# A change to a kernel

A Trainium2 kernel in raw Bass. Each change is traced through the code before it is run; then its result is given, and at the end why.

## The inputs

The reference program's inputs, by name, type and shape:

~~~text
L0_attn_X: float32 [8, 512, 128]
L0_attn_W_KQV: float32 [384, 128]
L0_attn_W_O: float32 [128, 128]
L0_ffn_norm_scale: float32 [128]
L0_ffn_gate_w: float32 [128, 8]
L0_ffn_gate_b: float32 [8]
L0_ffn_mlp1_w: float32 [8, 128, 512]
L0_ffn_mlp1_b: float32 [8, 512]
L0_ffn_mlp2_w: float32 [8, 256, 128]
L0_ffn_mlp2_b: float32 [8, 128]
~~~

## The kernel

This version passes the check below. Parts that the changes do not touch are left out, as marked.

~~~python
from contextlib import ExitStack
import numpy as np
import concourse.bass as bass
from concourse import mybir
F32 = mybir.dt.float32
BF16 = mybir.dt.bfloat16
I32 = mybir.dt.int32
U32 = mybir.dt.uint32
ALU = mybir.AluOpType
ACT = mybir.ActivationFunctionType
AX = mybir.AxisListType
P = 128
B, S, D = 8, 512, 128
H, DH = 16, 8
E, I = 8, 256
NQ = S // P
NT = B * NQ
HG = 4
NG = H // HG
HALF = H // 2
VC = 16
LIMIT, ALPHA, EPS, THETA = 7.0, 1.702, 1e-5, 10000.0
MASKED = -1e30
K_PART = (0, 0, 0, 1, 1, 2)
Q_PART = (0, 1, 2, 0, 1, 0)
MROW = 96
PT_AT = (0, 640, 1024, 512)
PT_COLS = 1280
UNITS = 5
GLU_AT = 5
STEPS = UNITS * H // 2
W1_AT, W2_AT, B2_AT, B1_AT = 0, 2 * I, 2 * I + 2 * D, 2 * I + 2 * D + D // 2
W_COLS = B1_AT + 8
GLU_B, LIN_LO, LIN_HI, LIN_B = (B1_AT + 2 * n for n in range(4))
NF = (B * S * 2) // P + E
LAG = 3
XBUF, FBUF, HBUF, WBUF = 3, 3, LAG, LAG + 1
MASKED_BY_PE = (0, 6, 7)
SELECTS = 3
def every_512(head):
    return bass.AP(tensor=head.tensor, offset=head.offset, ap=[head.ap[0], [512, 3], [1, P]])
def timeline():
    at = {i: [[] for _ in range(STEPS)] for i in range(-2, B + 2)}
    def put(i, k, name, which):
        at[i + k // STEPS][k % STEPS].append((name, which))
    for b in range(B):
        i = b - 2
        q0 = 11 if i >= 0 else 1
        if b >= 2:
            put(i, q0 - 3, "xq", b)
        for c in range(4):
            put(i, q0 + c, "Q", (b, c))
        for name, k in (("sum", 4), ("hi", 5), ("rest", 7), ("mid", 8), ("low", 10), ("parts", 11)):
            put(i, q0 + k, name, b)
        put(i, 25 if i >= 0 else q0 + 12, "stack", (b, 0))
        put(i, 39 if i >= 0 else q0 + 13, "stack", (b, 1))
        for f in range(2):
            k = 20 * (f + 1)
            put(b - 1, k, "msplit", (b, f))
            put(b - 1, k + 2, "mT", (b, f))
            put(b - 1, k + 2, "mout", (b, f))
            put(b - 1, k + 4, "min", (b, f))
        put(b, 5, "xv", b)
        put(b, 7, "V", b)
        for j in range(H // 2):
            if b not in MASKED_BY_PE:
                put(b, 5 * j + 5, "sel", (b, j))
        for g in range(NG):
            for kt in range(NQ):
                put(b, 10 * g + 12 + kt, "pv", (b, g, kt))
            put(b, 10 * g + 16, "oc", (b, g))
            put(b, 10 * g + 18, "OT", (b, g))
        put(b, 50, "AT", b)
        put(b, 52, "WO", b)
    put(-2, 5, "logits", 0)
    put(-2, 6, "rank", 0)
    put(-2, 6, "route", 0)
    put(-2, 8, "wload", 0)
    put(-2, 13, "rowt", 0)
    put(-2, 14, "e2", 0)
    put(-2, 15, "weigh", 0)
    put(-2, 20, "bias", 0)
    put(-1, 30, "bload", 0)
    for n in range(2 * NT):
        put(-1 if n < SCATTER_FIRST else 0, n if n < SCATTER_FIRST else (n - SCATTER_FIRST), "scatter", n)
    for n in range(NF + LAG):
        i, k = 1 + n // SLOTS, (n % SLOTS) * STEPS // SLOTS
        if n < NF:
            put(i, k - 3, "xload", n)
            put(i, k - 1, "wcopy", n)
            put(i, k + 2, "H", n)
            put(i, k + 3, "tanh", n)
            put(i, k + 3, "lift", n)
            put(i, k + GLU_AT, "glu", n)
        put(i, k, "F", n)
        if n >= LAG:
            put(i, k + 1, "yout", n)
    for c in range(B):
        i, k = (6, 10 * c) if c < 4 else (7, 9 * (c - 4))
        for r in range(2 * NQ):
            put(i, k + r, "gather", (c, r))
        put(i, k + 8, "cload", c)
        for m, d in enumerate((9, 10, 11, 12, 14)):
            put(i, k + d, "mix", (c, m))
        put(i, k + 13, "mtanh", c)
        late = (8 - i) * STEPS + 13 if c == B - 1 else k + 8
        put(i, late, "sload", c)
        late = late + 1 if c == B - 1 else k + 15
        put(i, late, "mix", (c, 5))
        put(i, late + 1, "mix", (c, 6))
        put(i, late + 2, "out", c)
    return at
SLOTS = 15
SCATTER_FIRST = 28
TIMELINE = timeline()
RING = ("Q", "V", "F", "H", "OT", "mT", "AT", "WO")
MIX = 7
def ordinals():
    nth, count, ring = {}, {}, []
    for i, steps in TIMELINE.items():
        for step in steps:
            for name, which in step:
                count[name] = count.get(name, 0) + 1
                nth[name, which] = count[name]
                if name in RING:
                    ring.append((name, which))
    return nth, ring
NTH, RING_USERS = ordinals()
RING_AT = {user: n for n, user in enumerate(RING_USERS)}
def steps():
    for i, ks in TIMELINE.items():
        for k, events in enumerate(ks):
            yield i, k, events
def atleast(eng, sem, n):
    if n > 0:
        eng.wait_ge(sem, n)
def build(nc, x_h, wq_h, wv_h, wo_h, cos_h, sin_h, scale_h, gate_w_h, gate_b_h, w1_h, b1_h, w2_h, b2_h, out_h):
    ctx = ExitStack()
    with ctx:
        def sb(name, shape, dt=F32):
            return ctx.enter_context(nc.sbuf_tensor(name, shape, dt))
        def sem(name):
            return ctx.enter_context(nc.semaphore(name))
        xall = sb("xall", [P, NT, D])
        weights = sb("weights", [P, E, W_COLS])
        chosen = xall[:, :, :].rearrange("p t d -> p (t d)")[:, 0:WBUF * W_COLS].rearrange("p (n c) -> p n c", n=WBUF)
        w1, b1 = weights[:, :, W1_AT:W1_AT + 2 * I], weights[:, :, B1_AT:B1_AT + 4]
        b2 = weights[:, :, B2_AT:B1_AT].bitcast(BF16)
# ... lines 149 to 159 left out
        xp = sb("xp", [P, S])
        xs = sb("xs", [P, XBUF, D])
        slot = sb("slot", [P, FBUF, 2 * P])
        glu, lin, tanh_g = (sb(n, [P, HBUF, I]) for n in ("glu", "lin", "tanh_g"))
        hid = lin
        rowmax = sb("rowmax", [P, NQ, H])
# ... lines 166 to 182 left out
        bank = ctx.enter_context(nc.psum_tensor("bank", [P, 8, 512], F32))
        ST_BANK, S_BANK, PV_BANK, RING_BANK = (0, 1), (2, 3), 4, (5, 6, 7)
        LOGIT_BANK, RANK_BANK = S_BANK
        X_AT, Y_AT = slice(0, P), slice(P, 2 * P)
        NE = NT * E
        lg, oh1, oh2, sc1, sc2, posb = (t[:, n, :] for t in (glu, lin, tanh_g) for n in range(2))
        tot, inc, cmpj = (actsT[:, 0:NE], actsT[:, NE:2 * NE], acts[:, 0:NE])
        cbf = acts[:, NE:NE + NE // 2].bitcast(BF16)
        small = slot[:, :, :].rearrange("p a b -> p (a b)")
        desc, jot, onef, v1, v2, nte, cn, e2, p1, idf = (small[:, NT * n:NT * (n + 1)] for n in range(10))
        desc = desc[:, 0:E]
# ... lines 194 to 198 left out
        def cbuf(n):
            return xall[:, NQ * n:NQ * (n + 1), :]
        y_in = [[cbuf(0), cbuf(1)], [cbuf(2), cbuf(3)]]
        x_c, xn_c, s_c, t_c = cbuf(4), cbuf(5), cbuf(6), cbuf(7)
        def dram(name, shape, dt=F32):
            return nc.dram_tensor(name, shape, dt).ap()
        xnT_d = dram("xnT_d", (P, B * S))
        xn_d = dram("xn_d", (B * S, D))
        s_d = dram("s_d", (B * S, D))
        sorted_d = dram("sorted_d", (NF * P, D))
        y_d = dram("y_d", (NF * P, D))
        parts_d = dram("parts_d", (2, 2, 3, DH, H * S), BF16)
        m_d = dram("m_d", (2, 3, HALF * S), BF16)
        b2_d = dram("b2_d", (3, E * D), BF16)
        small_in, big_in = sem("small_in"), sem("big_in")
        ident_made, consts_made, stacks_made = sem("ident_made"), sem("consts_made"), sem("stacks_made")
        zeroed, zero_rows, xn_out, xnT_out, bias_out, bias_in = (sem(n) for n in (
            "zeroed", "zero_rows", "xn_out", "xnT_out", "bias_out", "bias_in"))
        scattered, routed, rows_scaled, weights_made, weights_chosen = (sem(n) for n in (
            "scattered", "routed", "rows_scaled", "weights_made", "weights_chosen"))
        x_in = [sem(f"x_in{n}") for n in range(B)]
        r_dve, sq_done, xnT_copied, e2_done = sem("r_dve"), sem("sq_done"), sem("xnT_copied"), sem("e2_done")
        xnT_ready, logits_ready, ranks_ready = sem("xnT_ready"), sem("logits_ready"), sem("ranks_ready")
        rows_ready = sem("rows_ready")
        st_ready, exp_done, s_ready, max_done = (sem(n) for n in ("st_ready", "exp_done", "s_ready", "max_done"))
        selected, pv_done, o_copied, acts_done = (sem(n) for n in ("selected", "pv_done", "o_copied", "acts_done"))
        recip_done, pv_zeroed = sem("recip_done"), sem("pv_zeroed")
        split_done, m_written = sem("split_done"), [sem(f"m_written{n}") for n in range(2)]
        m_in = [sem(f"m_in{n}") for n in range(2)]
        stack_in = [[sem(f"stack{par}_in{half}") for half in range(2)] for par in range(2)]
        xq_in, xv_in = sem("xq_in"), sem("xv_in")
        roped, qk_sum, hi_done, rest_done, mid_done, low_done, parts_out = (sem(n) for n in (
            "roped", "qk_sum", "hi_done", "rest_done", "mid_done", "low_done", "parts_out"))
        ready = {n: sem(f"{n}_ready") for n in RING}
        mT_copied, v_copied, aT_copied, s_copied, s_out = (sem(n) for n in (
            "mT_copied", "v_copied", "aT_copied", "s_copied", "s_out"))
        xs_in = [sem(f"xs_in{n}") for n in range(XBUF)]
        y_out = [sem(f"y_out{n}") for n in range(FBUF)]
        slot_copied, halves_read, tanh_done, prod_done, hid_done, lin_biased = (sem(n) for n in (
            "slot_copied", "halves_read", "tanh_done", "prod_done", "hid_done", "lin_biased"))
        c_in, s_in, mix_step, mix_tanh, out_done = (sem(n) for n in ("c_in", "s_in", "mix_step", "mix_tanh", "out_done"))
        gathered = [sem("gathered0"), sem("gathered1")]
        reader = {"Q": (roped, 1), "V": (v_copied, 1), "F": (slot_copied, 1), "H": (halves_read, 2),
                  "OT": (acts_done, 1), "mT": (mT_copied, 1), "AT": (aT_copied, 1), "WO": (s_copied, 1)}
        def ring_bank(user):
            return bank[:, RING_BANK[RING_AT[user] % 3], :]
        def st_units(b, k):
            return b * STEPS + k + 1
        block = ctx.enter_context(nc.Block())
        @block.sync
        def _(sp):
            x_rows = x_h.rearrange("(b t p) d -> b p t d", p=P, t=NQ)
            xn_rows = xn_d.rearrange("(b t p) d -> b p t d", p=P, t=NQ)
            s_rows = s_d.rearrange("(b t p) d -> b p t d", p=P, t=NQ)
            out_rows = out_h.rearrange("(b t p) d -> b p t d", p=P, t=NQ)
            for b in range(B):
                sp.dma_start(xall[:, NQ * b:NQ * (b + 1), :], x_rows[b]).then_inc(x_in[b], 16)
            for dst, src in ((wq[:, :], wq_h), (scale[:, :], scale_h), (gate[:, :], gate_w_h), (cos[:, :], cos_h),
                             (sin[:, :], sin_h),
                             (gate_b[:, :], gate_b_h.partition_broadcast(P).rearrange("p a e -> p (a e)")),
                             (wv[:, :], wv_h), (wo[:, :], wo_h), (b1, b1_h.rearrange("p (e n) -> p e n", e=E)), (b2_raw[:, :], b2_h)):
                sp.dma_start(dst, src).then_inc(small_in, 16)
            for b in range(B):
                sp.wait_ge(rows_ready, NQ * (b + 1))
                sp.dma_start(xn_rows[b], xall[:, NQ * b:NQ * (b + 1), :]).then_inc(xn_out, 16)
            for b in range(B):
# ... lines 265 to 270 left out
            for i, k, events in steps():
                for name, a in events:
                    if name == "xv":
                        if a == 0:
                            sp.wait_ge(xnT_out, 16 * B)
                        sp.wait_ge(ready["Q"], NTH["Q", (min(a + 1, B - 1), 3)])
                        sp.dma_start(xp[:, :], xnT_d[:, a * S:(a + 1) * S]).then_inc(xv_in, 16)
                    elif name == "xq":
                        sp.wait_ge(ready["V"], NTH["V", a - 2])
                        sp.dma_start(xp[:, :], xnT_d[:, a * S:(a + 1) * S]).then_inc(xq_in, 16)
                    elif name == "mout":
# ... lines 282 to 297 left out
                    elif name == "stack":
# ... lines 299 to 302 left out
                        else:
                            sp.wait_ge(st_ready, st_units(b - 2, STEPS // 2 * (half + 1) - 1))
                        src, h0 = parts_d[b % 2], half * HALF
                        loads = [(qs, 0, 0, 0, 3), (qs, 24, 0, 0, 2), (qs, 40, 0, 0, 1)]
                        loads += [(ks, DH * r, 1, part, 1) for r, part in enumerate(K_PART)]
                        assert len(loads) == STACK_LOADS
                        for t, row, qk_at, lo, n in loads:
                            sp.dma_start(t[b % 2][row:row + DH * n, h0:h0 + HALF, :],
                                         src[qk_at, lo:lo + n, :, h0 * S:(h0 + HALF) * S].rearrange("c d x -> (c d) x")
                                         ).then_inc(stack_in[b % 2][half], 16)
                    elif name == "wload":
                        sp.dma_start(w1, w1_h.rearrange("p (e n) -> p e n", e=E)).then_inc(big_in, 16)
                        sp.dma_start(weights[:, :, W2_AT:W2_AT + 2 * D], w2_h.rearrange("p (e n) -> p e n", e=E)).then_inc(big_in, 16)
                    elif name == "bload":
# ... lines 317 to 320 left out
                        sp.dma_start(b2[0:3, :, :], b2_d.rearrange("c (e n) -> c e n", e=E)).then_inc(bias_in, 16)
                    elif name == "xload":
                        if a == 0:
                            sp.wait_ge(scattered, 16 * 2 * NT)
                        atleast(sp, ready["F"], a - XBUF + 1)
                        sp.dma_start(xs[:, a % XBUF, :], sorted_d[a * P:(a + 1) * P, :]).then_inc(xs_in[a % XBUF], 16)
                    elif name == "yout":
                        sp.wait_ge(slot_copied, a + 1)
                        sp.dma_start(y_d[(a - LAG) * P:(a - LAG + 1) * P, :], slot[:, a % FBUF, Y_AT]).then_inc(y_out[a % FBUF], 16)
                    elif name == "WO":
                        sp.wait_ge(s_copied, a + 1)
# ... lines 332 to 344 left out
            sp.wait_ge(xn_out, 16 * B)
            for s in range(FBUF):
                sp.wait_ge(y_out[s], 16 * NF // FBUF)
        @block.gpsimd
        def _(pool):
            n_made = [0]
            def made(ins):
                n_made[0] += 1
                ins.then_inc(consts_made, 1)
                return n_made[0]
# ... lines 355 to 371 left out
            made(nc.gpsimd.tensor_copy(identb[:, :], ident[:, :]))
            made(nc.gpsimd.iota(desc, pattern=[[-1, E]], base=E, channel_multiplier=0, allow_small_or_imprecise_dtypes=True))
            made(nc.gpsimd.iota(jot, pattern=[[P, NT]], base=0, channel_multiplier=0, allow_small_or_imprecise_dtypes=True))
            made(nc.gpsimd.iota(tio, pattern=[[1, NF]], base=0, channel_multiplier=0, allow_small_or_imprecise_dtypes=True))
            made(nc.gpsimd.memset(onef, 1.0))
            assert n_made[0] == CONSTS
# ... lines 378 to 387 left out
            for i, k, events in steps():
                for name, a in events:
# ... lines 390 to 404 left out
                    elif name == "low":
                        pool.wait_ge(mid_done, NTH["mid", a])
                        nc.gpsimd.tensor_tensor(parts[:, :, 2, :], qk[:, :, :], parts[:, :, 1, :], ALU.subtract).then_inc(low_done, 1)
                    elif name == "lift":
                        pool.wait_ge(halves_read, 2 * (a + 1))
                        for c in range(2):
                            at = slice(P * c, P * (c + 1))
                            nc.gpsimd.tensor_scalar(lin[:, a % HBUF, at], lin[:, a % HBUF, at],
                                                    chosen[:, a % WBUF, LIN_B + c:LIN_B + c + 1], None,
                                                    ALU.add).then_inc(lin_biased, 1)
                        pool.wait_ge(lin_biased, 2 * (a + 1))
                        nc.gpsimd.tensor_tensor(lin[:, a % HBUF, :], lin[:, a % HBUF, :], glu[:, a % HBUF, :],
                                                ALU.mult).then_inc(prod_done, 1)
                    elif name == "scatter":
# ... lines 419 to 426 left out
                    elif name == "gather":
                        c, r = a
                        if c == 0 and r == 0:
                            pool.wait_ge(scattered, 16 * 2 * NT)
                            for s in range(FBUF):
                                pool.wait_ge(y_out[s], 16 * NF // FBUF)
                        if r == 0 and c >= 2:
                            pool.wait_ge(mix_step, MIX * (c - 1))
# ... lines 435 to 440 left out
        def _(act):
# ... lines 442 to 449 left out
            def exponentials(b, k):
# ... lines 451 to 458 left out
                pt = probs[:, g % 2, :, :]
                src = bank[:, ST_BANK[k % 2], :]
                if u == 4:
                    dst = pt[:, h0:h0 + 2, PT_AT[2]:PT_AT[2] + 256]
                    src = src.rearrange("p (h q) -> p h q", h=2)
                else:
                    lo = 512 * (u % 2)
                    dst = pt[:, h0 + u // 2, lo:lo + 512]
                nc.scalar.activation(dst, src, ACT.Exp, scale=float(DH) ** -0.5).then_inc(exp_done, 1)
            for i, k, events in steps():
                if 0 <= i < B:
                    exponentials(i, k)
                for name, a in events:
                    if name == "oc":
                        b, g = a
                        act.wait_ge(pv_done, NTH["pv", (b, g, NQ - 1)])
                        atleast(act, ready["OT"], NTH["oc", a] - 1)
                        nc.scalar.copy(o_sb[:, :], bank[:, PV_BANK, :]).then_inc(o_copied, 1)
                    elif name == "V":
                        act.wait_ge(ready["V"], NTH["V", a])
                        if a == 0:
                            act.wait_ge(stacks_made, STACK_SETS)
                        else:
                            act.wait_ge(pv_done, NTH["pv", (a - 1, NG - 1, NQ - 1)])
                        nc.scalar.copy(vs[:, :, :, 0:DH], ring_bank((name, a)).rearrange("p (k h d) -> p k h d", k=NQ, h=H)
                                       ).then_inc(v_copied, 1)
                    elif name == "mT":
                        b, f = a
                        act.wait_ge(ready["mT"], NTH["mT", a])
                        atleast(act, m_written[f], 16 * b)
                        nc.scalar.copy(mT[:, f, :], ring_bank((name, a))[0:3 * HALF, 0:256].bitcast(BF16)).then_inc(mT_copied, 1)
                    elif name == "hi":
                        act.wait_ge(qk_sum, NTH["sum", a])
# ... lines 492 to 499 left out
                    elif name == "AT":
                        act.wait_ge(ready["AT"], NTH["AT", a])
                        atleast(act, ready["WO"], a)
                        nc.scalar.copy(actsT[:, :], ring_bank((name, a))).then_inc(aT_copied, 1)
                    elif name == "WO":
                        act.wait_ge(ready["WO"], NTH["WO", a])
                        nc.scalar.copy(s_sb[:, :], ring_bank((name, a))).then_inc(s_copied, 1)
                    elif name == "wcopy":
                        if a == 0:
# ... lines 509 to 511 left out
                            act.wait_ge(scattered, 16 * 2 * NT)
                        if a >= WBUF:
                            act.wait_ge(ready["F"], a)
                        e = act.value_load(expert[0:1, a:a + 1], min_val=0, max_val=E - 1)
                        src = weights[:, :, :].rearrange("p e n -> p (e n)")[:, bass.ds(e * W_COLS, W_COLS)]
                        nc.scalar.copy(chosen[:, a % WBUF, :], src).then_inc(weights_chosen, 1)
                    elif name == "F":
                        act.wait_ge(ready["F"], a + 1)
                        if a - FBUF >= LAG:
                            act.wait_ge(y_out[a % FBUF], 16 * youts(a - FBUF))
                        cols = slot_columns(a)
                        nc.scalar.copy(slot[:, a % FBUF, cols], ring_bank((name, a))[:, cols]).then_inc(slot_copied, 1)
                    elif name == "tanh":
                        act.wait_ge(halves_read, 2 * a + 1)
                        atleast(act, hid_done, a - HBUF + 1)
                        nc.scalar.activation(tanh_g[:, a % HBUF, :], glu[:, a % HBUF, :], ACT.Tanh, scale=ALPHA / 2).then_inc(tanh_done, 1)
                    elif name == "mtanh":
                        act.wait_ge(mix_step, MIX * a + 4)
                        nc.scalar.activation(y_in[a % 2][1], y_in[a % 2][0], ACT.Tanh, scale=0.5).then_inc(mix_tanh, 1)
        @block.vector
        def _(dve):
            n_r = [0]
            def link(ins):
                n_r[0] += 1
                ins.then_inc(r_dve, 1)
                dve.wait_ge(r_dve, n_r[0])
# ... lines 538 to 548 left out
            def rsqrt(dst, n_act):
                dve.wait_ge(sq_done, n_act)
                link(v.reciprocal(dst, sq[:, :]))
                link(v.tensor_tensor(rt[:, :], dst, dst, ALU.mult))
                link(v.tensor_tensor(rt[:, :], rt[:, :], va[:, :], ALU.mult))
                link(v.tensor_scalar(rt[:, :], rt[:, :], -0.5, 1.5, ALU.mult, ALU.add))
                link(v.tensor_tensor(dst, dst, rt[:, :], ALU.mult))
# ... lines 556 to 568 left out
            def te(ap):
                return ap.rearrange("p (t e) -> p t e", e=E)
            def et(ap):
                return ap.rearrange("p (e t) -> p e t", e=E)
            def over_e(ap):
                return ap.unsqueeze(2).to_broadcast([P, NT, E])
            def over_t(ap):
                return ap.unsqueeze(1).to_broadcast([P, NT, E])
            def top(vm, oh):
                link(v.tensor_reduce(vm, te(lg), AX.X, ALU.max))
                link(v.tensor_tensor(te(sc1), te(lg), over_e(vm), ALU.is_ge))
                link(v.tensor_tensor(te(sc1), te(sc1), over_t(desc), ALU.mult))
                link(v.tensor_reduce(idf, te(sc1), AX.X, ALU.max))
                link(v.tensor_tensor(te(oh), over_t(desc), over_e(idf), ALU.is_equal))
# ... lines 583 to 617 left out
            def row_maxima(b, k):
                u, j = k % UNITS, k // UNITS
                hd = 2 * j + u // 2
                dve.wait_ge(s_ready, st_units(b, k))
                src = bank[:, S_BANK[k % 2], :]
                if u == 4:
                    ins = v.tensor_reduce(rowmax[:, 1, 2 * j:2 * j + 2], src.rearrange("p (h k) -> p h k", h=2), AX.X, ALU.max)
                elif u % 2 == 0:
                    ins = v.tensor_reduce(rowmax[:, 3, hd:hd + 1], src, AX.X, ALU.max)
                else:
                    v.tensor_reduce(rowmax[:, 2, hd:hd + 1], src[:, 0:384], AX.X, ALU.max)
                    ins = v.tensor_reduce(rowmax[:, 0, hd:hd + 1], src[:, 384:512], AX.X, ALU.max)
                ins.then_inc(max_done, 1)
            for i, k, events in steps():
                if -1 <= i < B - 1:
                    row_maxima(i + 1, k)
                for name, a in events:
                    if name == "msplit":
                        b, f = a
                        done = 4 * (NTH["msplit", a] - 1)
                        dve.wait_ge(max_done, st_units(b, STEPS // 2 * (f + 1) - 1))
                        if b > 0:
                            dve.wait_ge(ready["mT"], NTH["mT", (b - 1, f)])
                        mx = rowmax[:, :, f * HALF:(f + 1) * HALF]
                        nm = msplit[:, f, :, :, :]
# ... lines 643 to 649 left out
                    elif name == "route":
                        route()
                    elif name == "rowt":
                        dve.wait_ge(xn_out, 16 * B)
                        dve.wait_ge(xnT_ready, B)
                        for t in range(NT):
                            v.tensor_scalar(xall[:, t, :], xall[:, t, :], rr[:, t:t + 1], None, ALU.mult).then_inc(rows_scaled, 1)
                    elif name == "weigh":
                        dve.wait_ge(e2_done, 1)
                        link(v.tensor_scalar(p1, e2, 1.0, None, ALU.add))
                        link(v.reciprocal(p1, p1))
                        link(v.tensor_scalar(wts[:, 0, :], p1, 0.5, None, ALU.mult))
                        link(v.tensor_tensor(wts[:, 1, :], wts[:, 0, :], e2, ALU.mult))
                    elif name == "bias":
                        dve.wait_ge(big_in, 32)
                        v.tensor_scalar(w1, w1, scale[:, 0:1], None, ALU.mult)
                        lin_b = b1[:, :, 2:4]
                        v.tensor_scalar(weights[:, :, LIN_HI:LIN_HI + 2], lin_b, -1.0, LIMIT, ALU.mult, ALU.add)
                        link(v.tensor_scalar(weights[:, :, LIN_B:LIN_B + 2], lin_b, 1.0, None, ALU.add))
                        link(v.tensor_scalar(weights[:, :, LIN_LO:LIN_LO + 2], lin_b, -1.0, -LIMIT, ALU.mult, ALU.add))
                        link(v.tensor_scalar(b2_raw[:, :], b2_raw[:, :], 2.0, None, ALU.mult))
                        link(v.tensor_copy(b2_parts[:, 0, :], b2_raw[:, :]))
                        link(v.tensor_tensor(b2_raw[:, :], b2_raw[:, :], b2_parts[:, 0, :], ALU.subtract))
                        link(v.tensor_copy(b2_parts[:, 1, :], b2_raw[:, :]))
                        v.tensor_tensor(b2_parts[:, 2, :], b2_raw[:, :], b2_parts[:, 1, :], ALU.subtract).then_inc(weights_made, 1)
                    elif name == "Q":
                        b, c = a
                        dve.wait_ge(ready["Q"], NTH["Q", a])
                        if c == 0:
                            atleast(dve, low_done, b)
                        dst, tab = ((qk, cos), (qk_sin, sin))[c % 2]
                        v.tensor_tensor(dst[:, c // 2, :], ring_bank((name, a)), tab[:, :], ALU.mult).then_inc(roped, 1)
                    elif name == "H":
                        src = ring_bank((name, a))
                        w = chosen[:, a % WBUF, :]
                        dve.wait_ge(ready["H"], a + 1)
                        for c in range(2):
                            ins = v.tensor_scalar(glu[:, a % HBUF, P * c:P * (c + 1)], src[:, P * c:P * (c + 1)],
                                                  w[:, GLU_B + c:GLU_B + c + 1], LIMIT, ALU.add, ALU.min)
                        ins.then_inc(halves_read, 1)
                        for c in range(2):
                            ins = v.tensor_scalar(lin[:, a % HBUF, P * c:P * (c + 1)], src[:, I + P * c:I + P * (c + 1)],
                                                  w[:, LIN_LO + c:LIN_LO + c + 1], w[:, LIN_HI + c:LIN_HI + c + 1],
                                                  ALU.max, ALU.min)
                        ins.then_inc(halves_read, 1)
                    elif name == "glu":
                        dve.wait_ge(tanh_done, a + 1)
                        dve.wait_ge(prod_done, a + 1)
                        v.scalar_tensor_tensor(hid[:, a % HBUF, :], tanh_g[:, a % HBUF, :], 1.0, lin[:, a % HBUF, :],
                                               ALU.add, ALU.mult).then_inc(hid_done, 1)
                    elif name == "OT":
                        b, g = a
                        dve.wait_ge(ready["OT"], NTH["OT", a])
                        o4 = ring_bank((name, a)).rearrange("p (t c r) -> p t c r", t=NQ, c=HG)
                        v.reciprocal(recip[:, :, :], o4[:, :, :, DH]).then_inc(recip_done, 1)
                        dve.wait_ge(recip_done, NTH["OT", a])
                        atleast(dve, s_out, 16 * b)
                        dst = acts[:, :].rearrange("p (t g c d) -> p t g c d", t=NQ, g=NG, c=HG)[:, :, g, :, :]
                        v.tensor_tensor(dst, o4[:, :, :, 0:DH], recip[:, :, :].unsqueeze(3).to_broadcast([P, NQ, HG, DH]),
                                        ALU.mult).then_inc(acts_done, 1)
                    elif name == "mix":
                        c, m = a
                        y1, y2 = y_in[c % 2]
                        if m in (0, 1):
                            wt = wts[:, m, NQ * c:NQ * (c + 1)].unsqueeze(2).to_broadcast([P, NQ, D])
                            dve.wait_ge(gathered[c % 2], 16 * 2 * NQ * (c // 2 + 1))
                            ins = v.tensor_tensor((y1, y2)[m], (y1, y2)[m], wt, ALU.mult)
                        else:
                            dve.wait_ge(mix_step, MIX * c + m)
                        if m == 2:
                            ins = v.tensor_tensor(y1, y1, y2, ALU.add)
                        elif m == 3:
                            dve.wait_ge(c_in, 32 * (c + 1))
# ... lines 723 to 732 left out
                        ins.then_inc(mix_step, 1)
        @block.tensor
        def _(pe):
            pe.wait_ge(ident_made, 2)
            for b in range(B):
# ... lines 738 to 740 left out
                for t in range(NQ):
                    ins = nc.tensor.transpose(bank[:, b % 4, P * t:P * (t + 1)], xall[:, NQ * b + t, :], ident[:, :])
                ins.then_inc(xnT_ready, 1)
            def score_keys_by_queries(b, k):
                u, j, par = k % UNITS, k // UNITS, b % 2
                ha, hb = 2 * j, 2 * j + 1
                if k in (0, STEPS // 2):
                    pe.wait_ge(m_in[k // (STEPS // 2)], 16 * (b + 1))
                atleast(pe, exp_done, st_units(b, k) - 2)
                out = bank[:, ST_BANK[k % 2], :]
# ... lines 751 to 753 left out
                for n, (h, kt, col) in enumerate(todo):
                    w = S - P * kt
                    ins = nc.tensor.matmul(out[:, col:col + w], ks[par][:, h, P * kt:P * (kt + 1)],
                                           qs[par][:, h, P * kt:S], start=(n == 0 or not by_pe), stop=not by_pe,
                                           skip_group_check=by_pe)
                if by_pe:
# ... lines 760 to 763 left out
                    eye = identb[:, :].unsqueeze(1).to_broadcast([P, len(todo), P])
                    ins = nc.tensor.matmul(dst, mask2[:, 0, :], eye, start=False, stop=True, skip_group_check=True)
                ins.then_inc(st_ready, 1)
            def score_queries_by_keys(b, k):
                u, j, par = k % UNITS, k // UNITS, b % 2
                ha, hb = 2 * j, 2 * j + 1
                if k in (0, STEPS // 2):
                    pe.wait_ge(stack_in[b % 2][k // (STEPS // 2)], STACK_LOADS * 16 * (b // 2 + 1))
                if b == 0 and k == 0:
                    pe.wait_ge(routed, 1)
# ... lines 774 to 777 left out
                for n, (h, qt, col) in enumerate(todo):
                    w = P * (qt + 1)
                    nc.tensor.matmul(out[:, col:col + w], qs[par][0:MROW, h, P * qt:P * (qt + 1)],
                                     ks[par][0:MROW, h, 0:w], start=(n == 0), stop=False, skip_group_check=True)
                if u == 4:
                    dst, m = out.rearrange("p (h k q) -> p h k q", h=2, k=2)[:, :, 1, :], mask2[:, :, :]
                elif u % 2:
                    dst, m = out[:, 256:512].rearrange("p (k q) -> p k q", k=2), mask2[:, :, :]
                else:
                    dst, m = out[:, 384:512], mask2[:, 0, :]
                nc.tensor.matmul(dst, identb[:, :], m, start=False, stop=True, skip_group_check=True).then_inc(s_ready, 1)
            for i, k, events in steps():
                if 0 <= i < B:
                    score_keys_by_queries(i, k)
                if -1 <= i < B - 1:
                    score_queries_by_keys(i + 1, k)
                for name, a in events:
                    if name == "logits":
                        pe.wait_ge(xnT_copied, B)
                        pe.wait_ge(r_dve, R_GATE)
                        for t in range(NT):
                            ins = nc.tensor.matmul(bank[:, LOGIT_BANK, E * t:E * (t + 1)], xnT[:, P * t:P * (t + 1)], gate[:, :],
                                                   start=True, stop=True)
                        ins.then_inc(logits_ready, 1)
                    elif name == "rank":
                        pe.wait_ge(r_dve, R_CNT)
                        nc.tensor.matmul(bank[:, RANK_BANK, 0:NE], ltri[:, :], cbf, start=True, stop=True)
                        nc.tensor.matmul(bank[:, RANK_BANK, NE:2 * NE], onesb[:, :], cbf, start=True, stop=True).then_inc(ranks_ready, 1)
                    elif name == "pv":
                        b, g, kt = a
                        if kt == 0:
                            if b in MASKED_BY_PE:
                                pe.wait_ge(exp_done, st_units(b, 2 * UNITS * (g + 1) - 1))
                            else:
                                pe.wait_ge(selected, SELECTS * NTH["sel", (b, 2 * g + 1)])
                            atleast(pe, o_copied, NTH["oc", (b, g)] - 1)
                            if g == 0:
                                pe.wait_ge(v_copied, b + 1)
                                if b == 0:
                                    pe.wait_ge(pv_zeroed, 1)
                        w = S - P * kt
                        for c in range(HG):
                            ins = nc.tensor.matmul(bank[32 * c:32 * c + VC, PV_BANK, P * kt:S], vs[:, kt, HG * g + c, :],
                                                   probs[:, g % 2, c, PT_AT[kt]:PT_AT[kt] + w],
                                                   start=(kt == 0), stop=(kt == NQ - 1), skip_group_check=True)
                        ins.then_inc(pv_done, 1)
                    if name not in RING:
                        continue
                    if RING_AT[name, a] >= 3:
                        before = RING_USERS[RING_AT[name, a] - 3]
                        seen, signals = reader[before[0]]
                        pe.wait_ge(seen, signals * NTH[before])
                    dst = ring_bank((name, a))
                    if name == "Q":
                        b, c = a
                        if b < 2:
                            pe.wait_ge(xnT_copied, b + 1)
                            if b == 0 and c == 0:
                                pe.wait_ge(small_in, 16 * SMALL_LOADS)
                            src = xnT[:, b * S:(b + 1) * S]
                        else:
                            pe.wait_ge(xq_in, 16 * NTH["xq", b])
                            src = xp[:, :]
                        ins = nc.tensor.matmul(dst, wq[:, P * c:P * (c + 1)], src, start=True, stop=True)
                    elif name == "V":
                        pe.wait_ge(xv_in, 16 * (a + 1))
                        for t in range(NQ):
                            ins = nc.tensor.matmul(dst[:, P * t:P * (t + 1)], xp[:, P * t:P * (t + 1)], wv[:, :], start=True, stop=True)
                    elif name == "mT":
                        pe.wait_ge(split_done, 4 * NTH["msplit", a])
                        for t in range(NQ):
                            ins = nc.tensor.transpose(dst.bitcast(BF16)[0:3 * HALF, P * t:P * (t + 1)],
                                                      msplit[:, a[1], t, :, :].rearrange("p c h -> p (c h)"), identb[:, :])
                    elif name == "OT":
                        pe.wait_ge(o_copied, NTH["oc", a])
                        for t in range(NQ):
                            ins = nc.tensor.transpose(dst[:, P * t:P * (t + 1)], o_sb[:, P * t:P * (t + 1)], ident[:, :])
                    elif name == "AT":
                        pe.wait_ge(acts_done, NTH["OT", (a, NG - 1)])
                        for t in range(NQ):
                            ins = nc.tensor.transpose(dst[:, P * t:P * (t + 1)], acts[:, P * t:P * (t + 1)], ident[:, :])
                    elif name == "WO":
                        pe.wait_ge(aT_copied, a + 1)
                        for t in range(NQ):
                            ins = nc.tensor.matmul(dst[:, P * t:P * (t + 1)], actsT[:, P * t:P * (t + 1)], wo[:, :], start=True, stop=True)
                    elif name == "F":
                        if a == 0:
                            pe.wait_ge(weights_chosen, 1)
                        if a >= LAG:
                            pe.wait_ge(hid_done, a - LAG + 1)
                            w = chosen[:, (a - LAG) % WBUF, :]
                            for c in range(2):
                                nc.tensor.matmul(dst[:, Y_AT], hid[:, a % HBUF, P * c:P * (c + 1)],
                                                 w[:, W2_AT + D * c:W2_AT + D * (c + 1)], start=(c == 0), stop=False)
                            ins = nc.tensor.matmul(dst[:, Y_AT], ones3[:, :], w[:, B2_AT:B1_AT].bitcast(BF16), start=False, stop=True)
                        if a < NF:
                            pe.wait_ge(xs_in[a % XBUF], 16 * (a // XBUF + 1))
                            ins = nc.tensor.transpose(dst[:, X_AT], xs[:, a % XBUF, :], ident[:, :])
                    elif name == "H":
                        pe.wait_ge(slot_copied, a + 1)
                        pe.wait_ge(weights_chosen, a + 1)
                        w = chosen[:, a % WBUF, :]
                        for c in range(2 * I // P):
                            ins = nc.tensor.matmul(dst[:, P * c:P * (c + 1)], w[:, P * c:P * (c + 1)], slot[:, a % FBUF, X_AT],
                                                   start=True, stop=True)
                    ins.then_inc(ready[name], 1)
SMALL_LOADS, STACK_LOADS = 10, 9
CONSTS, STACK_SETS = 12, 9
R_VAR, R_MS, R_GATE, R_CNT, R_TOP, R_RANKS = 3, 11, 12, 31, 32, 40
def slot_columns(n):
    return slice(0 if n < NF else P, P if n < LAG else 2 * P)
def youts(n):
    return len(range(n, LAG - 1, -FBUF))
def rope_tables():
    inv = (1.0 / np.float32(THETA) ** (np.arange(0, DH, 2, dtype=np.float32) / np.float32(DH))).astype(np.float32)
    f = np.arange(S, dtype=np.float32)[None, :] * inv[:, None]
    cos, sin = np.cos(f.astype(np.float64)), np.sin(f.astype(np.float64))
    cos = np.repeat(cos, 2, axis=0)
    sin = np.stack([-sin, sin], axis=1).reshape(DH, S)
    return tuple(np.ascontiguousarray(np.repeat(t, H, axis=0).astype(np.float32)) for t in (cos, sin))
def kernel(L0_attn_X, L0_attn_W_KQV, L0_attn_W_O, L0_ffn_norm_scale, L0_ffn_gate_w, L0_ffn_gate_b,
           L0_ffn_mlp1_w, L0_ffn_mlp1_b, L0_ffn_mlp2_w, L0_ffn_mlp2_b):
    import concourse.bacc as _bacc
    from concourse.bass_utils import run_bass_kernel_spmd as _run
    c = np.ascontiguousarray
    wt = np.asarray(L0_attn_W_KQV)
    order = np.array([h * DH + d for d in range(DH) for h in range(H)])
    swapped = np.array([h * DH + (d ^ 1) for d in range(DH) for h in range(H)])
    wk, wqm, wvm = wt[0:D], wt[D:2 * D], wt[2 * D:3 * D]
    wq = np.concatenate([wqm[order], wqm[swapped], wk[order], wk[swapped]], axis=0).T
    w1 = np.asarray(L0_ffn_mlp1_w).reshape(E, D, I, 2).transpose(1, 0, 3, 2).reshape(D, E * 2 * I)
    b1 = np.asarray(L0_ffn_mlp1_b).reshape(E, 2, P, 2).transpose(2, 0, 3, 1).reshape(P, E * 4)
    w2 = np.asarray(L0_ffn_mlp2_w).reshape(E, 2, P, D).transpose(2, 0, 1, 3).reshape(P, E * 2 * D)
    cos, sin = rope_tables()
    arrays = {
        "x": np.asarray(L0_attn_X).reshape(B * S, D), "wq": wq, "wv": wvm.T, "wo": np.asarray(L0_attn_W_O).T,
        "cos_t": cos, "sin_t": sin, "norm_scale": np.asarray(L0_ffn_norm_scale).reshape(D, 1),
# ... lines 915 to 919 left out
    aps = [nc.dram_tensor("in_" + n, a.shape, mybir.dt.from_np(a.dtype), kind="ExternalInput").ap() for n, a in arrays.items()]
    out = nc.dram_tensor("out", (B * S, D), F32, kind="ExternalOutput").ap()
# ... lines 922 to 925 left out
~~~

## The check

Each version is built for the chip and then run in the instruction-level simulator with its race detector on. The run must end, and the outputs must be finite and agree with the reference within bounds. A version can fail by a data race, a semaphore race, a deadlock, NaN or inf, wrong values, a read of memory that it has not written, or a refusal by the build. The simulator fills memory that was never written with NaN and refuses most reads of bytes that still belong to an earlier tile. The race detector takes semaphore waits and drains, with what follows from them, as order. Queue order serves between TensorE's matmuls and transposes, except in the row-tile case below; on another engine it does not order a compute instruction's write after an earlier compute instruction's read, whatever the distance. It also counts as data races, when nothing orders them, two engines on one PSUM bank and 32-partition quadrant, reads included; two matmuls from different row tiles of one tiling mode into one bank and quadrant; and two Pool instructions in which different Q7 cores both read or both write the same 16 partitions, the cores being counted from each operand's start partition. A wait on an engine's compute instruction covers its earlier compute instructions. Most reads of SBUF or PSUM bytes last written under another tensor's name are refused, padding included.

## Change 1, to the kernel above

~~~diff
--- before.py
+++ after.py
@@ -27,14 +27,18 @@
 PT_AT = (0, 640, 1024, 512)
 PT_COLS = 1280
 UNITS = 5
+H_AT = 2
+TANH_AT = 3
+LIFT_AT = 3
 GLU_AT = 5
+XLOAD_AHEAD = 5
 STEPS = UNITS * H // 2
 W1_AT, W2_AT, B2_AT, B1_AT = 0, 2 * I, 2 * I + 2 * D, 2 * I + 2 * D + D // 2
 W_COLS = B1_AT + 8
 GLU_B, LIN_LO, LIN_HI, LIN_B = (B1_AT + 2 * n for n in range(4))
 NF = (B * S * 2) // P + E
 LAG = 3
-XBUF, FBUF, HBUF, WBUF = 3, 3, LAG, LAG + 1
+XBUF, FBUF, HBUF, WBUF = 6, 3, LAG, LAG + 1
 MASKED_BY_PE = (0, 6, 7)
 SELECTS = 3
 def every_512(head):
@@ -43,6 +47,8 @@
     at = {i: [[] for _ in range(STEPS)] for i in range(-2, B + 2)}
     def put(i, k, name, which):
         at[i + k // STEPS][k % STEPS].append((name, which))
+    def first(i, k, name, which):
+        at[i + k // STEPS][k % STEPS].insert(0, (name, which))
     for b in range(B):
         i = b - 2
         q0 = 11 if i >= 0 else 1
@@ -86,11 +92,12 @@
     for n in range(NF + LAG):
         i, k = 1 + n // SLOTS, (n % SLOTS) * STEPS // SLOTS
         if n < NF:
-            put(i, k - 3, "xload", n)
+            put(i, k - XLOAD_AHEAD, "xload", n)
             put(i, k - 1, "wcopy", n)
-            put(i, k + 2, "H", n)
-            put(i, k + 3, "tanh", n)
-            put(i, k + 3, "lift", n)
+            put(i, k + H_AT, "H", n)
+            first(i, k + H_AT + 1, "G", n)
+            put(i, k + TANH_AT, "tanh", n)
+            put(i, k + LIFT_AT, "lift", n)
             put(i, k + GLU_AT, "glu", n)
         put(i, k, "F", n)
         if n >= LAG:
@@ -229,6 +236,7 @@
         xq_in, xv_in = sem("xq_in"), sem("xv_in")
         roped, qk_sum, hi_done, rest_done, mid_done, low_done, parts_out = (sem(n) for n in (
             "roped", "qk_sum", "hi_done", "rest_done", "mid_done", "low_done", "parts_out"))
+        lin_ready = sem("lin_ready")
         ready = {n: sem(f"{n}_ready") for n in RING}
         mT_copied, v_copied, aT_copied, s_copied, s_out = (sem(n) for n in (
             "mT_copied", "v_copied", "aT_copied", "s_copied", "s_out"))
@@ -687,6 +695,10 @@
                             ins = v.tensor_scalar(glu[:, a % HBUF, P * c:P * (c + 1)], src[:, P * c:P * (c + 1)],
                                                   w[:, GLU_B + c:GLU_B + c + 1], LIMIT, ALU.add, ALU.min)
                         ins.then_inc(halves_read, 1)
+                    elif name == "G":
+                        src = ring_bank(("H", a))
+                        w = chosen[:, a % WBUF, :]
+                        dve.wait_ge(lin_ready, a + 1)
                         for c in range(2):
                             ins = v.tensor_scalar(lin[:, a % HBUF, P * c:P * (c + 1)], src[:, I + P * c:I + P * (c + 1)],
                                                   w[:, LIN_LO + c:LIN_LO + c + 1], w[:, LIN_HI + c:LIN_HI + c + 1],
@@ -821,6 +833,12 @@
                                                    probs[:, g % 2, c, PT_AT[kt]:PT_AT[kt] + w],
                                                    start=(kt == 0), stop=(kt == NQ - 1), skip_group_check=True)
                         ins.then_inc(pv_done, 1)
+                    elif name == "G":
+                        w, dst = chosen[:, a % WBUF, :], ring_bank(("H", a))
+                        for c in range(2, 4):
+                            ins = nc.tensor.matmul(dst[:, P * c:P * (c + 1)], w[:, P * c:P * (c + 1)], slot[:, a % FBUF, X_AT],
+                                                   start=True, stop=True)
+                        ins.then_inc(lin_ready, 1)
                     if name not in RING:
                         continue
                     if RING_AT[name, a] >= 3:
@@ -877,7 +895,7 @@
                         pe.wait_ge(slot_copied, a + 1)
                         pe.wait_ge(weights_chosen, a + 1)
                         w = chosen[:, a % WBUF, :]
-                        for c in range(2 * I // P):
+                        for c in range(2):
                             ins = nc.tensor.matmul(dst[:, P * c:P * (c + 1)], w[:, P * c:P * (c + 1)], slot[:, a % FBUF, X_AT],
                                                    start=True, stop=True)
                     ins.then_inc(ready[name], 1)
~~~

### Trace

1. The diff, hunk by hunk.
 - Constants: new `H_AT = 2`, `TANH_AT = 3`, `LIFT_AT = 3`, `XLOAD_AHEAD = 5`; `XBUF` goes from 3 to 6, which sizes the SBUF tensor `xs` and the list `xs_in`.
 - `timeline`: new helper `first`, which inserts an event at the front of a step.
 - `timeline`: `xload` moves from k-3 to k-5; a new event `G` is put at the front of step k+3; H, tanh and lift keep their offsets.
 - Semaphores: new `lin_ready`.
 - Vector: the two `lin` instructions leave `H` for `G`, behind `lin_ready >= a + 1`.
 - Tensor: new branch `G` runs the matmuls c = 2, 3 into `ring_bank(("H", a))` columns 256:512 and increments `lin_ready`; `H` keeps c = 0, 1.

2. `XBUF` and its semaphores. `xs` grows by 3 × 128 × 4 = 1536 bytes per partition, which is small. Load a = 6 reuses slot 0 behind `atleast(sp, ready["F"], a - XBUF + 1)` = 1, so F 0 has transposed slot 0. PE waits `16 * (a // XBUF + 1)`: 16 for a = 0, 32 for a = 6. For the last, a = 71, slot 5, the wait is 16 × 12 = 192, and slot 5 takes loads 5, 11, ..., 71, twelve of them. PE met the earlier value of a slot before F incremented, so two loads of one slot never mix on a semaphore. This closes.

3. Earlier `xload`: can SP block something that it waits for? Load 0 falls at i = 1, k = -5, which is i = 0, step 35. It waits `scattered >= 16 * 2 * NT`, with 2·NT = 64. Scatters 28 to 63 sit at i = 0, steps 0 to 35. The last one therefore stands in the same step, on Pool. SP has by then issued every event that it puts in earlier steps, and the FFN puts come after the attention puts within step 35. For a middle load, a = 30 (i = 3, k = 0), the event is at i = 2, step 35 and needs F 24, put at i = 2, k = 24. No cycle shows in the printed lines; the scatter body is left out.

4. Where does `G` stand against the other events? `STEPS` is 40 and `SLOTS` is 15, so the k values are 0, 2, 5, 8, 10, ..., 34, 37. For a = 0: F at step 0, H at step 2, G at the front of step 3. For a = 1: F at 2, H at 4, G at 5. For a = 14: F at 37, H at 39, G at step 0 of the next i. For a = 71 (i = 5, slot 11, k = 29): H at 31, G at 32. G of a always precedes H of a + 1, since slots are at least two steps apart. `halves_read` thus reaches 2a + 1 after H and 2a + 2 after G, both from Vector. `tanh` (2a + 1) and `lift` (2a + 2) still name the right halves.

5. Ring bank lifetime for `G`. `G` is not in `RING`, so it takes no bank and meets `continue`. The bank is reused by the third ring user after H, which waits `halves_read` 2·NTH, that is, after the lin read. Could that user precede `G` on PE and block for ever? After H 0 in step 2 only F 1 is put before `G` opens step 3, so the third user comes after `G`. No deadlock here.

6. Operands that `G` reads. `slot[:, a % FBUF, X_AT]` is rewritten by ACT for F a + 3, behind `ready["F"] >= a + 4`, and PE issues that F after `G` of a; the Trainium skill states that matmuls start and complete in program order, so the increment covers `G`. `chosen[:, a % WBUF, :]` is rewritten at wcopy a + 4, behind `ready["F"] >= a + 4`, that is, F a + 3, which is also later than `G`. H's waits on `slot_copied` and `weights_chosen` stand earlier on the same queue. Vector's writes of `lin` slot a % 3 follow `hid` a - 3, read by F a, which precedes H a. These close.

7. The bank itself. H's PE branch writes columns 0:256 of one PSUM bank on all 128 partitions and increments `ready["H"]`. Vector then waits `ready["H"] >= a + 1` and reads `src[:, P * c:P * (c + 1)]` for c = 0, 1 from that bank. Meanwhile PE reaches `G` and writes columns 256:512 of the same bank. Before the change all four matmuls finished before Vector's first read, because the increment hung on the last one. Is there now a wait on `halves_read` before `G`'s matmuls? The new branch has none: it goes straight from `dst = ring_bank(("H", a))` to `nc.tensor.matmul`.

8. Could another PE wait between H and G order Vector's glu read indirectly? Trip a = 0, i = 1. Ring order near it: F 0 (step 0), mT (1, 1) (step 2, from 42 of i = 0), H 0, F 1 (step 2). F 1 waits for the reader of three users before, which is F 0, hence `slot_copied`, an ACT copy that does not depend on Vector's H 0 read.

9. Step 3 then starts with the two score routines. `score_keys_by_queries` shows `exp_done >= st_units - 2`, an exponential of step 1 on ACT. `score_queries_by_keys` has lines 774 to 777 left out; a wait there for row maxima would name units that Vector runs at the head of its steps. Unit 2 is reduced before the H event of step 2, so even a wait for it would not cover the glu read. The unit after it, of step 3, has not been scored yet and cannot be waited for. The `m_in` waits occur at steps 0 and 20 only. For a = 14, H at 39 and G at 0 of the next i meets `m_in[0]`, whose `min` stands far earlier.

10. Does the disjointness of columns help? The Trainium skill's PSUM page states that two engines on one bank and 32-partition quadrant collide even at disjoint columns, TensorE write against VectorE read included. The operands cover all four quadrants on both sides. `start=True` in `G` clears only status bits, so no numeric fault follows from that. The reverse direction, `G`'s write against the later lin read, is ordered by `lin_ready`.

11. Weighing. The xs ring, the semaphore counts, the slot lifetimes and the event order hold. The unordered pair is PE's `G` matmuls into H's bank against Vector's glu read of that bank; it is there for the first tile a = 0 and for the others, and no printed wait closes it. The forecast is a data race as a PSUM bank conflict, met at H 0 and G 0 before any output is compared.

Verdict before the run: it fails with a data race (chance of passing: 4 in 100).

### Result

The version failed with a data race.

~~~text
PsumBankConflict: PSUM bank conflict (core 0): DVE READ(bank) and the earlier PE WRITE(bank) both use PSUM bank 5, partitions 0-31, and nothing orders them: the earlier instruction is PE instruction #496 and engine DVE is only synchronized with PE instructions through #488.
Prior Instruction I-7312 :  PE Matmult out=[dt.float32@bank_set+2944:[[4096, 128], [1, 128]]] in=[dt.float32@slot_set:[[768, 128], [1, 128]], dt.float32@xall_set+384:[[4096, 128], [1, 128]]] start_tensor_calc=True stop_tensor_calc=True tile_size=(128, 128) tile_position=(0, 0)  update:S[lin_ready]++1
Current Instruction I-4955 : DVE TensorScalarPtr wait:S[H_ready]>=1 out=[dt.float32@glu_set:[[768, 128], [1, 128]]] in=[dt.float32@bank_set+2560:[[4096, 128], [1, 128]], dt.float32@xall_set+832:[[4096, 128], [1, 1]], 7] op0=AluOpType.add reverse0=False op1=AluOpType.min reverse1=False apply_transpose=False is_tensor_scalar_addr=False is_scalar_tensor_tensor=False is_tensor_tensor_scan=False negate_second_output=False 
  F
~~~

## Trying a fix

Step 7 found it: PE #496, updating `lin_ready`, is `G` 0, c = 3 (2944 - 2560 = 384); DVE reads c = 0 in bank 5, synchronized only through PE #488. The message's tail is cut. `G` needs a PE wait for the glu read.

~~~diff
--- before.py
+++ after.py
@@ -836,4 +836,5 @@
                     elif name == "G":
                         w, dst = chosen[:, a % WBUF, :], ring_bank(("H", a))
+                        pe.wait_ge(halves_read, 2 * a + 1)
                         for c in range(2, 4):
                             ins = nc.tensor.matmul(dst[:, P * c:P * (c + 1)], w[:, P * c:P * (c + 1)], slot[:, a % FBUF, X_AT],
~~~

Vector raises `halves_read` to 2a + 1 on its last glu read of tile a, so `G` writes the bank only afterwards, and `lin_ready` orders the lin read behind `G`. The increment to 2a + 2 needs `lin_ready`, so it follows the new wait. Vector's `H` precedes `G` in the timeline and needs only earlier events in printed lines, so no cycle shows. The earlier loads and the left-out lines remain the risk. Chance of passing: 91 in 100.

The patched version passed the check.

The run confirms that one wait on `halves_read` before `G` cures the fault: in every tile the c = 2, 3 matmuls follow the glu read. The split, `XBUF` = 6 and the earlier `xload` stay. Given up is the overlap of `G`'s writes with that read, and PE work queued behind `G` waits too. The pass does not prove the larger ring or the earlier loads singly, and the patched version was not run on a chip.

## Why change 1 failed

The deciding rule stands in the check and in the skill's PSUM page: two engines on one bank and 32-partition quadrant conflict, disjoint columns included. Before the change `ins.then_inc(ready[name], 1)` hung on the fourth matmul of `H`, so Vector read only after all writes. A chip would be harmed whenever the two overlap: that page reports `PSUM_COLLISION`, status 1004 and mostly wrong data for readers.

The trace in hindsight. Step 7 decided it, and step 8 holds on recount: F 1 waits on F 0's `slot_copied`. Step 9 touched left-out lines 774 to 777, but argued that any row-maximum wait they could hold concerns units reduced before the glu read; the message's lack of order between the two agrees. The result confirms tile 0 as the first meeting. That later tiles collide is not run, because the check stopped there. The patched version keeps the larger `xs` ring and the earlier `xload`, and its pass agrees with steps 2 and 3.

To carry over. When a group of matmuls into one PSUM bank is split so that a reader starts after the first part, check that the later writes wait for that read wherever both touch the same 32-partition quadrant: disjoint columns there do not separate two engines, while a different bank or a different quadrant does.
